# Attention-phase source gathers on the GpSimd queue: look-ahead depth, reuse of the node work area, and placement of the output scatters

A Trainium2 kernel in raw Bass, reviewed for correctness before it was run.

## The reference

~~~python
import numpy as np
import jax
import jax.numpy as jnp
def _softmax(x, axis=-1):
    return jax.nn.softmax(x, axis=axis)
def _gelu(x):
    return jax.nn.gelu(x, approximate=True)
def _silu(x):
    return jax.nn.silu(x)
def _sigmoid(x):
    return jax.nn.sigmoid(x)
def _layernorm(x, axis=-1, eps=1e-05):
    m = jnp.mean(x, axis=axis, keepdims=True)
    v = jnp.var(x, axis=axis, keepdims=True)
    return (x - m) / jnp.sqrt(v + eps)
def _scatter_add(tgt, idx, src, axis=0):
    return tgt.at[idx].add(src)
def _segment_sum(src, seg, n):
    return jax.ops.segment_sum(src, seg, n)
kernel_name = 'mk_gnn_resnorm_d2_gnn_r32_a7576c'
def setup_inputs(seed: int=0):
    np.random.seed(seed)
    _w = jnp.asarray
    def _rec_inputs():
        import jax
        import jax.numpy as jnp
        _gk = jax.random.key(seed)
        x = -0.0001006 + 1 * jax.random.normal(jax.random.fold_in(_gk, 1), (50000, 96), jnp.float32)
        src = jax.random.randint(jax.random.fold_in(_gk, 2), (25000,), 0, 50000, jnp.int32)
        dst = jax.random.randint(jax.random.fold_in(_gk, 3), (25000,), 0, 50000, jnp.int32)
        _o = jnp.argsort(dst, stable=True)
        src = src[_o]
        dst = dst[_o]
        edge_attr_32 = 0.000196303 + 1.00016 * jax.random.normal(jax.random.fold_in(_gk, 11), (25000, 32), jnp.float32)
        edge_attr_96 = 5.93493e-05 + 1.00006 * jax.random.normal(jax.random.fold_in(_gk, 12), (25000, 96), jnp.float32)
        return (x, src, dst, edge_attr_32, edge_attr_96)
    x, src, dst, edge_attr_32, edge_attr_96 = _rec_inputs()
    def _L0_gnn_setup():
        import jax, jax.numpy as jnp
        import numpy as np
        N, E = (50000, 25000)
        ND, ED = (96, 32)
        def _gelu(x):
            return jax.nn.gelu(x, approximate=False)
        key = jax.random.key(seed)
        ks = jax.random.split(key, 16)
        s = lambda fan_in: 1.0 / np.sqrt(fan_in)
        inp = {'x': jax.random.normal(ks[0], (N, ND), jnp.float32), 'edge_index': jax.random.randint(ks[1], (2, E), 0, N, jnp.int32), 'edge_attr': jax.random.normal(ks[2], (E, ED), jnp.float32), 'mW1': jax.random.uniform(ks[3], (ND + ED, ND), jnp.float32, -s(ND + ED), s(ND + ED)), 'mb1': jnp.zeros((ND,), jnp.float32), 'mW2': jax.random.uniform(ks[4], (ND, ND), jnp.float32, -s(ND), s(ND)), 'mb2': jnp.zeros((ND,), jnp.float32), 'gW1': jax.random.uniform(ks[5], (ND + ED, ND), jnp.float32, -s(ND + ED), s(ND + ED)), 'gb1': jnp.zeros((ND,), jnp.float32), 'gW2': jax.random.uniform(ks[6], (ND, 1), jnp.float32, -s(ND), s(ND)), 'gb2': jnp.zeros((1,), jnp.float32), 'uW1': jax.random.uniform(ks[7], (2 * ND, ND), jnp.float32, -s(2 * ND), s(2 * ND)), 'ub1': jnp.zeros((ND,), jnp.float32), 'uW2': jax.random.uniform(ks[8], (ND, ND), jnp.float32, -s(ND), s(ND)), 'ub2': jnp.zeros((ND,), jnp.float32), 'ln_g': jnp.ones((ND,), jnp.float32), 'ln_b': jnp.zeros((ND,), jnp.float32)}
        return inp
    _L0_gnn_all = _L0_gnn_setup()
    _L0_gnn_in = {k: v for k, v in _L0_gnn_all.items() if k in ('mW1', 'mb1', 'mW2', 'mb2', 'gW1', 'gb1', 'gW2', 'gb2', 'uW1', 'ub1', 'uW2', 'ub2', 'ln_g', 'ln_b')}
    del _L0_gnn_all
    def _L1_gnn_setup():
        import jax, jax.numpy as jnp
        import numpy as np
        N_NODES = 50000
        N_EDGES = 25000
        IN_DIM = 96
        NUM_HEADS = 8
        HEAD_DIM = IN_DIM // NUM_HEADS
        key = jax.random.key(seed)
        ks = jax.random.split(key, 11)
        s = 1.0 / np.sqrt(IN_DIM)
        return {'x': jax.random.normal(ks[0], (N_NODES, IN_DIM), dtype=jnp.float32), 'edge_index': jax.random.randint(ks[1], (2, N_EDGES), 0, N_NODES, dtype=jnp.int64), 'edge_attr': jax.random.normal(ks[2], (N_EDGES, IN_DIM), dtype=jnp.float32), 'Wq': jax.random.normal(ks[3], (IN_DIM, IN_DIM), dtype=jnp.float32) * s, 'bq': jax.random.normal(ks[4], (IN_DIM,), dtype=jnp.float32) * s, 'Wk': jax.random.normal(ks[5], (IN_DIM, IN_DIM), dtype=jnp.float32) * s, 'bk': jax.random.normal(ks[6], (IN_DIM,), dtype=jnp.float32) * s, 'We': jax.random.normal(ks[7], (IN_DIM, IN_DIM), dtype=jnp.float32) * s, 'be': jax.random.normal(ks[8], (IN_DIM,), dtype=jnp.float32) * s, 'Wv': jax.random.normal(ks[9], (IN_DIM, IN_DIM), dtype=jnp.float32) * s, 'bv': jax.random.normal(ks[10], (IN_DIM,), dtype=jnp.float32) * s}
    _L1_gnn_all = _L1_gnn_setup()
    _L1_gnn_in = {k: v for k, v in _L1_gnn_all.items() if k in ('Wq', 'bq', 'Wk', 'bk', 'We', 'be', 'Wv', 'bv')}
    del _L1_gnn_all
    return {'x': x, 'src': src, 'dst': dst, 'edge_attr_32': edge_attr_32, 'edge_attr_96': edge_attr_96, 'L0_gnn_mW1': _L0_gnn_in['mW1'], 'L0_gnn_mb1': _L0_gnn_in['mb1'], 'L0_gnn_mW2': _L0_gnn_in['mW2'], 'L0_gnn_mb2': _L0_gnn_in['mb2'], 'L0_gnn_gW1': _L0_gnn_in['gW1'], 'L0_gnn_gb1': _L0_gnn_in['gb1'], 'L0_gnn_gW2': _L0_gnn_in['gW2'], 'L0_gnn_gb2': _L0_gnn_in['gb2'], 'L0_gnn_uW1': _L0_gnn_in['uW1'], 'L0_gnn_ub1': _L0_gnn_in['ub1'], 'L0_gnn_uW2': _L0_gnn_in['uW2'], 'L0_gnn_ub2': _L0_gnn_in['ub2'], 'L0_gnn_ln_g': _L0_gnn_in['ln_g'], 'L0_gnn_ln_b': _L0_gnn_in['ln_b'], 'L1_gnn_Wq': _L1_gnn_in['Wq'], 'L1_gnn_bq': _L1_gnn_in['bq'], 'L1_gnn_Wk': _L1_gnn_in['Wk'], 'L1_gnn_bk': _L1_gnn_in['bk'], 'L1_gnn_We': _L1_gnn_in['We'], 'L1_gnn_be': _L1_gnn_in['be'], 'L1_gnn_Wv': _L1_gnn_in['Wv'], 'L1_gnn_bv': _L1_gnn_in['bv']}
def reference(x, src, dst, edge_attr_32, edge_attr_96, L0_gnn_mW1, L0_gnn_mb1, L0_gnn_mW2, L0_gnn_mb2, L0_gnn_gW1, L0_gnn_gb1, L0_gnn_gW2, L0_gnn_gb2, L0_gnn_uW1, L0_gnn_ub1, L0_gnn_uW2, L0_gnn_ub2, L0_gnn_ln_g, L0_gnn_ln_b, L1_gnn_Wq, L1_gnn_bq, L1_gnn_Wk, L1_gnn_bk, L1_gnn_We, L1_gnn_be, L1_gnn_Wv, L1_gnn_bv):
    import jax
    import jax.numpy as jnp
    def _L0_gnn_ref(x, edge_index, edge_attr, mW1, mb1, mW2, mb2, gW1, gb1, gW2, gb2, uW1, ub1, uW2, ub2, ln_g, ln_b):
        import jax, jax.numpy as jnp
        import numpy as np
        N, E = (50000, 25000)
        ND, ED = (96, 32)
        def _gelu(x):
            return jax.nn.gelu(x, approximate=False)
        src, dst = (edge_index[0], edge_index[1])
        edge_input = jnp.concatenate([x[src], edge_attr], axis=-1)
        messages = _gelu(edge_input @ mW1 + mb1) @ mW2 + mb2
        gates = jax.nn.sigmoid(_gelu(edge_input @ gW1 + gb1) @ gW2 + gb2)
        aggregated = jax.ops.segment_sum(messages * gates, dst, num_segments=x.shape[0])
        combined = jnp.concatenate([x, aggregated], axis=-1)
        update = _gelu(combined @ uW1 + ub1) @ uW2 + ub2
        h = x + update
        mu = jnp.mean(h, axis=-1, keepdims=True)
        var = jnp.mean(jnp.square(h - mu), axis=-1, keepdims=True)
        return (h - mu) * jax.lax.rsqrt(var + 1e-05) * ln_g + ln_b
    def _L1_gnn_ref(x, edge_index, edge_attr, Wq, bq, Wk, bk, We, be, Wv, bv):
        import jax, jax.numpy as jnp
        import numpy as np
        N_NODES = 50000
        N_EDGES = 25000
        IN_DIM = 96
        NUM_HEADS = 8
        HEAD_DIM = IN_DIM // NUM_HEADS
        N = x.shape[0]
        H, D = (NUM_HEADS, HEAD_DIM)
        Q_h = (x @ Wq + bq).reshape(N, H, D)
        K_h = (x @ Wk + bk).reshape(N, H, D)
        V_h = (x @ Wv + bv).reshape(N, H, D)
        E = (edge_attr @ We + be).reshape(-1, H, D)
        src_idx = edge_index[0]
        dst_idx = edge_index[1]
        src = K_h[src_idx]
        dest = Q_h[dst_idx]
        score = src * dest / jnp.sqrt(jnp.asarray(D, x.dtype))
        score = score * E
        score = jnp.exp(jnp.clip(score.sum(-1, keepdims=True), -5.0, 5.0))
        msg = V_h[src_idx] * score
        wV = jax.ops.segment_sum(msg, dst_idx, num_segments=N)
        Z = jax.ops.segment_sum(score, dst_idx, num_segments=N)
        h_out = wV / (Z + 1e-06)
        return h_out.reshape(N, H * D)
    edge_index = jnp.stack([src, dst])
    x = _layernorm(x + _L0_gnn_ref(x, edge_index, edge_attr_32, L0_gnn_mW1, L0_gnn_mb1, L0_gnn_mW2, L0_gnn_mb2, L0_gnn_gW1, L0_gnn_gb1, L0_gnn_gW2, L0_gnn_gb2, L0_gnn_uW1, L0_gnn_ub1, L0_gnn_uW2, L0_gnn_ub2, L0_gnn_ln_g, L0_gnn_ln_b), axis=-1)
    x = _layernorm(x + _L1_gnn_ref(x, edge_index, edge_attr_96, L1_gnn_Wq, L1_gnn_bq, L1_gnn_Wk, L1_gnn_bk, L1_gnn_We, L1_gnn_be, L1_gnn_Wv, L1_gnn_bv), axis=-1)
    return x
_drawn_inputs = setup_inputs
def setup_inputs(seed=0):
    import zlib
    import numpy as np
    out = dict(_drawn_inputs(seed))
    spreads = {'L0_gnn_mb1': (0.0, 2.0),
     'L0_gnn_mb2': (0.0, 2.0),
     'L0_gnn_gb1': (0.0, 2.0),
     'L0_gnn_ub1': (0.0, 0.439),
     'L0_gnn_ub2': (0.0, 0.1),
     'L0_gnn_ln_g': (1.0, 0.2),
     'L0_gnn_ln_b': (0.0, 0.1)}
    factors = {'edge_attr_32': 8.0,
     'L0_gnn_mW1': 8.0,
     'L0_gnn_mW2': 8.0,
     'L0_gnn_gW1': 8.0,
     'L0_gnn_gW2': 8.0,
     'L1_gnn_bq': 6.228,
     'L1_gnn_bk': 6.401,
     'L1_gnn_be': 5.57}
    for name, (base, spread) in spreads.items():
        noise = np.random.default_rng([zlib.crc32(name.encode()), seed]).standard_normal(out[name].shape)
        drawn = base * np.exp(spread * noise) if base else spread * noise
        out[name] = jnp.asarray(drawn.astype(out[name].dtype))
    for name, factor in factors.items():
        out[name] = (out[name] * factor).astype(out[name].dtype)
    return out
~~~

## The kernel before

This version passed the check below.

Parts that the change does not touch are left out, as marked.

~~~python
from contextlib import ExitStack
import numpy as np
import concourse.bass as bass
from concourse import mybir
P = 128
N, E, D, DE = 50000, 25000, 96, 32
HEADS = 8
HD = D // HEADS
DH = D + HEADS
EJ = 4
EROWS = P * EJ
EGROUPS = -(-E // EROWS)
EFULL = EGROUPS - 1
ETAIL = E - EFULL * EROWS
ETAIL_J, ETAIL_P = ETAIL // P, ETAIL % P
ETILES = EGROUPS * EJ
TQ = 96
TFULL, TTAIL = E // P, E % P
NJ = 8
NROWS = P * NJ
NGROUPS = -(-N // NROWS)
ZJ = 10
ZSTEPS = -(-N // (P * ZJ))
XSLOTS = 4
AHEAD = 24
EDGE_LEAD, LEAD, LEAD_LATER, BEHIND = 8, 4, 2, 7
EA_FROM = (0, 1, 5, 16, 27, 38, EGROUPS)
NEEDS = 4
GTURNS = 4
FAR = 1 << 20
BANK = 512
MAGIC = 0x5F3759DF
EPS = 1e-5
F32 = mybir.dt.float32
I32 = mybir.dt.int32
ALU = mybir.AluOpType
ACT = mybir.ActivationFunctionType
assert TTAIL == ZSTEPS
assert EGROUPS == NGROUPS and 2 * TQ < TFULL < ETILES and ETAIL_P
assert BEHIND > LEAD and AHEAD > LEAD
def per_slot(i, slots=2):
    return 16 * (i // slots + 1)
def of_group(g, turns=2):
    return 16 * EJ * (g // turns + 1)
def build(nc, x, src, dst, ea32, ea96, mW1, mb1, mW2, mb2, gW1, gb1, gW2, gb2, uW1, ub1, uW2, ub2,
          ln_g, ln_b, Wq, bq, Wk, bk, We, be, Wv, bv, ident_c, heads_c, spare_c, bounds_c, out):
    with ExitStack() as ctx:
        def sb(name, shape, dt=F32):
            return ctx.enter_context(nc.sbuf_tensor(name, shape, dt))
        def sem(name):
            return ctx.enter_context(nc.semaphore(name))
        agg_d = nc.dram_tensor("agg_d", [ZSTEPS * P * ZJ, D], F32).ap()
        x1_d = agg_d[0:N, :]
        cont_d = nc.dram_tensor("cont_d", [1, EGROUPS * EROWS + EJ], F32).ap()
        ident = sb("ident", [P, P])
        heads = sb("heads", [D, DH])
        mW1s, gW1s = sb("mW1s", [P, D]), sb("gW1s", [P, D])
        mW2s, gW2c, gW2s = sb("mW2s", [D + 1, D]), sb("gW2c", [D, 1]), sb("gW2s", [D, D])
        uW1x, uW1a, uW2s = sb("uW1x", [D, D]), sb("uW1a", [D, D]), sb("uW2s", [D + 1, D])
        mW2T, mU = sb("mW2T", [D, D + 1]), sb("mU", [D + 1, D])
        centre = sb("centre", [D, D])
        uW2m = sb("uW2m", [D + 1, 2])
        Wqs, Wks, Wes, Wvs = sb("Wqs", [D, D]), sb("Wks", [D, D]), sb("Wes", [D, D]), sb("Wvs", [D, DH])
        mb1s, gb1s, gb2s, ub1s = (sb(n, [D, 1]) for n in ("mb1s", "gb1s", "gb2s", "ub1s"))
        bqs, bks, bes, bvs = sb("bqs", [D, 1]), sb("bks", [D, 1]), sb("bes", [D, 1]), sb("bvs", [DH, 1])
        lng, lnb = sb("lng", [P, D]), sb("lnb", [P, D])
        zeros = sb("zeros", [P, ZJ * D])
        src_i = sb("src_i", [P, EGROUPS, EJ], I32)
        group_dst = sb("group_dst", [1, EGROUPS + 1])
        starts_ends = sb("starts_ends", [1, 2, NGROUPS])
        ones, beside = sb("ones", [NGROUPS, NGROUPS]), sb("beside", [NGROUPS, 2])
        reached = sb("reached", [NGROUPS, 2, EGROUPS])
        bounds = sb("bounds", [1, 2, NGROUPS], I32)
        pairs = sb("pairs", [1, 2, 2, EGROUPS], I32)
        need = sb("need", [1, 2, 2, EGROUPS], I32)
        need_agg, need_x1 = need[:, :, 0, :], need[:, :, 1, :]
        put_at = sb("put_at", [P, EGROUPS, EJ], I32)
        spare, spare_f = sb("spare", [P, EGROUPS, EJ], I32), sb("spare_f", [P, EGROUPS, EJ])
        dst_at = sb("dst_at", [P, EGROUPS, EJ], I32)
        wide = sb("wide", [P, EGROUPS * EJ, D + DE])
        rows = wide[:, :, 0:D]
        x_in = sb("x_in", [P, XSLOTS, NJ * D])
        tile_rows = x_in[0:TQ, :, :].rearrange("q s f -> q (s f)").rearrange("q (n h p) -> q n h p", h=3, p=P)
        src_r, dst_r, next_r = (tile_rows[:, n].bitcast(I32) for n in range(3))
        src_f, dst_f, same_f, put_f = (tile_rows[:, n] for n in range(3, 7))
        nT = sb("nT", [D + 1, 2, NJ * P])
        node_work = sb("node_work", [P, 6, 2, NJ * D])
        hg, xb, y, agg_in, x1o, oo = (node_work[:, k, :, :] for k in range(6))
        bn = sb("bn", [P, 2, NJ, 6])
        mean, mdif, sqs, nv = (sb(n, [P, k, NJ]) for n, k in (("mean", 1), ("mdif", 2), ("sqs", 2), ("nv", 3)))
        nvar, nroot, nhalf = sb("nvar", [P, 3, NJ]), sb("nroot", [P, 3, NJ]), sb("nhalf", [P, 3, NJ])
        nscale, nshift = sb("nscale", [P, 2, 3, NJ]), sb("nshift", [P, 2, NJ])
        einT = sb("einT", [P, 2, EROWS])
        xT = einT[0:D, :, :]
        hidden = [sb(n, [DH, EROWS]) for n in ("hidden0", "hidden1", "hidden2", "hidden3")]
        gm, gg, gate = (t[0:D, :] for t in hidden[0:3])
        gm1 = hidden[0][0:D + 1, :]
        mask = sb("mask", [DH, 2, EROWS])
        seg = sb("seg", [DH, 2, EROWS])
        ahead = node_work[:, :, :, :].rearrange("p k s f -> p (k s f)").rearrange("p (r j f) -> p r j f", j=EJ, f=D)
        ea = sb("ea", [P, 2, EJ, D])
        kS, kq, kqe = (t[0:D, :] for t in hidden[0:3])
        clip = hidden[3]
        score = sb("score", [DH, EROWS])
        yc = sb("yc", [P, 2, EJ, D])
        zr = sb("zr", [P, 2, EJ, HEADS])
        cbn = sb("cbn", [P, EJ, 6])
        csum, cdif, csqs, cv = (sb(n, [P, EJ]) for n in ("csum", "cdif", "csqs", "cv"))
        cvar, croot, chalf = sb("cvar", [P, EJ]), sb("croot", [P, EJ]), sb("chalf", [P, EJ])
        cscale, cshift = sb("cscale", [P, 2, EJ]), sb("cshift", [P, 2, EJ])
        ps = ctx.enter_context(nc.psum_tensor("ps", [P, 8, BANK], F32))
        spread_ends, spread_next, spread_cols = ps[0:NGROUPS, 4, 0:NGROUPS], ps[0:EGROUPS, 4, 64:64 + EGROUPS], ps[0:NGROUPS, 4, 128:130]
        counts = ps[0:1, 4, 192:192 + 2 * EGROUPS].rearrange("a (k g) -> a k g", k=2)
        def two_banks(b):
            return ps[:, b:b + 2, 0:EJ * D]
        nTf = nT[0:D, :, :].rearrange("p s c -> p (s c)")
        opT = [[nTf[:, 0:512], nTf[:, 512:1024], nTf[:, 1024:1536]],
               [nTf[:, 1536:2048], einT[0:D, 0, :], einT[0:D, 1, :]]]
        pads_set = sem("pads_set")
        edge_weights_loaded = sem("edge_weights_loaded")
        weights_loaded, index_loaded = sem("weights_loaded"), sem("index_loaded")
        first_loaded, src_loaded, ident_loaded = sem("first_loaded"), sem("src_loaded"), sem("ident_loaded")
        group_loaded = sem("group_loaded")
        src_cast, src_turned, src_made = sem("src_cast"), sem("src_turned"), sem("src_made")
        dst_cast, put_cast, dst_turned = sem("dst_cast"), sem("put_cast"), sem("dst_turned")
        centre_step = sem("centre_step")
        index_made, same_made, cont_stored = sem("index_made"), sem("same_made"), sem("cont_stored")
        needs_step, needs_made, spread, counted = sem("needs_step"), sem("needs_made"), sem("spread"), sem("counted")
        weights_made, zeros_stored = sem("weights_made"), sem("zeros_stored")
        xs_gathered = [sem(f"xs_gathered{t}") for t in range(GTURNS)]
        ea32_loaded = [sem(f"ea32_loaded{k}") for k in range(len(EA_FROM) - 1)]
        ein_turned, einT_copied = sem("ein_turned"), sem("einT_copied")
        hidden_summed, gelu_done = sem("hidden_summed"), sem("gelu_done")
        message_summed, gate_summed = sem("message_summed"), sem("gate_summed")
        tanh_done, gated = sem("tanh_done"), sem("gated")
        mask_loaded = [sem("mask_loaded0"), sem("mask_loaded1")]
        scanned, agg_summed, agg_copied = sem("scanned"), sem("agg_summed"), sem("agg_copied")
        agg_added = [sem("agg_added0"), sem("agg_added1")]
        agg_loaded = [sem("agg_loaded0"), sem("agg_loaded1")]
        x_loaded = [sem(f"x_loaded{s}") for s in range(XSLOTS)]
        x_turned, xT_copied, node_summed = sem("x_turned"), sem("xT_copied"), sem("node_summed")
        x_centred = sem("x_centred")
        node_gelu, update_summed = sem("node_gelu"), sem("update_summed")
        hg_made, xb_made, y_made = sem("hg_made"), sem("xb_made"), sem("y_made")
        stats_step, root_step, norms_ready = sem("stats_step"), sem("root_step"), sem("norms_ready")
        h_measured, y_measured = sem("h_measured"), sem("y_measured")
        x1_made, out_made = sem("x1_made"), sem("out_made")
        x1_stored = [sem("x1_stored0"), sem("x1_stored1")]
        out_stored = [sem("out_stored0"), sem("out_stored1")]
        xd_gathered = [sem(f"xd_gathered{t}") for t in range(3)]
        x1s_gathered = [sem(f"x1s_gathered{t}") for t in range(GTURNS)]
        ea_loaded = [sem("ea_loaded0"), sem("ea_loaded1")]
        cmask_loaded = [sem("cmask_loaded0"), sem("cmask_loaded1")]
        ops_turned, opsT_copied = sem("ops_turned"), sem("opsT_copied")
        k_summed, q_summed, e_summed, v_summed = (sem(n) for n in ("k_summed", "q_summed", "e_summed", "v_summed"))
        k_biased, kq_made, kqe_made = sem("k_biased"), sem("kq_made"), sem("kqe_made")
        heads_summed, clipped, score_made = sem("heads_summed"), sem("clipped"), sem("score_made")
        weighed, cscanned, seg_turned = sem("weighed"), sem("cscanned"), sem("seg_turned")
        z_step, hc_made, yc_made = sem("z_step"), sem("hc_made"), sem("yc_made")
        cstats_step, croot_step, cnorm_ready = sem("cstats_step"), sem("croot_step"), sem("cnorm_ready")
        fin_made = sem("fin_made")
        lnb_placed, folded = sem("lnb_placed"), sem("folded")
        spare_loaded, spare_cast = sem("spare_loaded"), sem("spare_cast")
        out_scattered = [sem(f"out_scattered{t}") for t in range(GTURNS)]
        edge_weights = [(mW1s[:], mW1), (gW1s[:], gW1), (mW2s[0:D, :], mW2), (gW2c[:], gW2), (uW1a[:], uW1[D:2 * D, :])]
# ... lines 166 to 168 left out
        EDGE_WEIGHTS = 16 * (len(edge_weights) + len(edge_biases) + 2)
        WEIGHTS = 16 * (len(weights) + len(biases) + 6)
# ... lines 171 to 177 left out
        def _(sp):
            def tile_load(to, of, base, landed):
                sp.dma_start(to[:, 1, :], of[base + TQ * P:base + 2 * TQ * P].rearrange("(q p) -> q p", p=P)).then_inc(landed, 16)
                sp.dma_start(to[0:TFULL - 2 * TQ, 2, :], of[base + 2 * TQ * P:base + TFULL * P].rearrange("(q p) -> q p", p=P)).then_inc(landed, 16)
                sp.dma_start(to[TFULL - 2 * TQ:TFULL - 2 * TQ + 1, 2, 0:TTAIL - base], of[base + TFULL * P:E].rearrange("(a p) -> a p", a=1)).then_inc(landed, 16)
            for j in range(EJ):
                sp.dma_start(src_i[:, 0, j:j + 1], src[j * P:(j + 1) * P].rearrange("(p a) -> p a", a=1)).then_inc(group_loaded, 16)
            sp.dma_start(src_r[:, 0, :], src[0:TQ * P].rearrange("(q p) -> q p", p=P)).then_inc(first_loaded, 16)
            sp.dma_start(dst_r[:, 0, :], dst[0:TQ * P].rearrange("(q p) -> q p", p=P)).then_inc(index_loaded, 16)
            sp.dma_start(next_r[:, 0, :], dst[1:TQ * P + 1].rearrange("(q p) -> q p", p=P)).then_inc(index_loaded, 16)
            sp.wait_ge(pads_set, 4)
            tile_load(src_r, src, 0, src_loaded)
            tile_load(dst_r, dst, 0, index_loaded)
            tile_load(next_r, dst, 1, index_loaded)
            sp.dma_start(bounds[:], bounds_c).then_inc(index_loaded, 16)
            sp.dma_start(spare[:], spare_c).then_inc(spare_loaded, 16)
            def edge_attributes(k):
                a, b = EA_FROM[k] * EJ, min(EA_FROM[k + 1] * EJ, TFULL)
                sp.dma_start(wide[:, a:b, D:D + DE], ea32[a * P:b * P, :].rearrange("(j p) f -> p j f", p=P)).then_inc(ea32_loaded[k], 16)
                if EA_FROM[k + 1] == EGROUPS:
                    sp.dma_start(wide[0:ETAIL_P, TFULL, D:D + DE], ea32[TFULL * P:E, :]).then_inc(ea32_loaded[k], 16)
            edge_attributes(0)
            edge_attributes(1)
            sp.wait_ge(same_made, 1)
            sp.wait_ge(pads_set, 5)
            sp.dma_start(cont_d[:, 0:1], zeros[0:1, 0:1]).then_inc(cont_stored, 16)
            sp.dma_start(cont_d[:, 1:1 + 2 * TQ * P].rearrange("a (h q p) -> (a q) h p", h=2, p=P), same_f[:, 0:2, :]).then_inc(cont_stored, 16)
            sp.dma_start(cont_d[:, 1 + 2 * TQ * P:1 + ETILES * P].rearrange("a (q p) -> (a q) p", p=P), same_f[0:ETILES - 2 * TQ, 2, :]).then_inc(cont_stored, 16)
            sp.wait_ge(cont_stored, 48)
            for g in range(EGROUPS):
                if g >= 2:
                    sp.wait_ge(scanned, g - 1)
                sp.dma_start(mask[0:D, g % 2, :], cont_d[:, g * EROWS:(g + 1) * EROWS].broadcast_to([D, EROWS])).then_inc(mask_loaded[g % 2], 16)
                if g < ZSTEPS:
                    sp.dma_start(agg_d[g * P * ZJ:(g + 1) * P * ZJ, :].rearrange("(p j) f -> p (j f)", j=ZJ), zeros[:]).then_inc(zeros_stored, 16)
                if 2 <= g < len(EA_FROM) - 1:
                    edge_attributes(g)
            sp.wait_ge(needs_made, 2)
            def update_step(i):
                s = i % 2
                if 5 <= i < NGROUPS + 5:
                    sp.wait_ge(x1_made, i - 4)
                    if i == NGROUPS + 4:
                        sp.wait_ge(x1_stored[s], slot_total(s))
                    sp.dma_start(node_rows(x1_d, i - 5), x1o[:, 1 - s, :]).then_inc(x1_stored[1 - s], 16)
                if 0 <= i + 3 < NGROUPS:
                    if i >= 1:
                        sp.wait_ge(xb_made, i)
                    sp.dma_start(x_in[:, (i + 3) % XSLOTS, :], node_rows(x, i + 3)).then_inc(x_loaded[(i + 3) % XSLOTS], 16)
                if 0 <= i + 2 < NGROUPS:
                    if i >= 0:
                        sp.wait_ge(node_summed, i + 1)
                    landed = [sp.value_load(need_agg[0:1, t, i + 2:i + 3], min_val=16 * EJ, max_val=EJ * slot_total(0)) for t in range(2)]
                    for t in range(2):
                        sp.wait_ge(agg_added[t], landed[t])
                    if i == -2:
                        sp.wait_ge(zeros_stored, 16 * ZSTEPS)
                    sp.dma_start(agg_in[:, s, :], node_rows(agg_d, i + 2)).then_inc(agg_loaded[s], 16)
                if i >= 6:
                    sp.wait_ge(out_made, i - 5)
                    if i == NGROUPS + 5:
                        sp.wait_ge(out_stored[1 - s], slot_total(1 - s))
                    sp.dma_start(node_rows(out, i - 6), oo[:, s, :]).then_inc(out_stored[s], 16)
            for i in range(-3, NGROUPS + 6):
                update_step(i)
            for g in range(EGROUPS):
                s = g % 2
                if g >= 2:
                    sp.wait_ge(ops_turned, (g - 1) * 3)
                if g == EFULL:
                    sp.dma_start(ea[:, s, 0:ETAIL_J, :], ea96[EFULL * EROWS:TFULL * P, :].rearrange("(j p) f -> p j f", p=P)).then_inc(ea_loaded[s], 16)
                    sp.dma_start(ea[0:ETAIL_P, s, ETAIL_J, :], ea96[TFULL * P:E, :]).then_inc(ea_loaded[s], 16)
                else:
                    sp.dma_start(ea[:, s, :, :], ea96[g * EROWS:(g + 1) * EROWS, :].rearrange("(j p) f -> p j f", p=P)).then_inc(ea_loaded[s], 16)
                if g >= 2:
                    sp.wait_ge(cscanned, g - 1)
                sp.dma_start(mask[:, s, :], cont_d[:, g * EROWS:(g + 1) * EROWS].broadcast_to([DH, EROWS])).then_inc(cmask_loaded[s], 16)
            for t in range(GTURNS):
                sp.wait_ge(out_scattered[t], of_group(EGROUPS - 1 - (EGROUPS - 1 - t) % GTURNS, GTURNS))
        @block.gpsimd
        def _(pool):
            def rows_at(index, g, j):
                return bass.IndirectOffsetOnAxis(ap=index[:, g, j:j + 1], axis=0)
            for g in range(EGROUPS):
                if g == 0:
                    pool.wait_ge(group_loaded, 16 * EJ)
                if g == 1:
                    pool.wait_ge(src_made, 1)
                if g == TQ // EJ:
                    pool.wait_ge(src_made, 2)
                if g >= GTURNS:
                    pool.wait_ge(xs_gathered[g % GTURNS], of_group(g - GTURNS, GTURNS))
                if g >= EDGE_LEAD:
                    pool.wait_ge(einT_copied, g - EDGE_LEAD + 1)
                for j in range(EJ):
                    pool.indirect_dma_start(rows[:, g * EJ + j, :], None, x, rows_at(src_i, g, j)).then_inc(xs_gathered[g % GTURNS], 16)
            pool.wait_ge(index_made, 2)
            pool.wait_ge(zeros_stored, 16 * ZSTEPS)
            for g in range(EGROUPS):
                pool.wait_ge(agg_copied, g + 1)
                if g >= 2:
                    pool.wait_ge(agg_added[g % 2], of_group(g - 2))
                for j in range(EJ):
                    pool.indirect_dma_start(agg_d, rows_at(put_at, g, j), rows[:, g * EJ + j, :], None).then_inc(agg_added[g % 2], 16)
            def needs_from(g):
                ahead_of = min(NEEDS, EGROUPS - g)
                _, values = nc.values_load_multi_w_load_instructions(need_x1[0:1, :, g:g + ahead_of], engines=[mybir.EngineType.Pool], min_val=16, max_val=slot_total(0))
                return [values[k::ahead_of] for k in range(ahead_of)]
            pool.wait_ge(needs_made, 2)
            needs = needs_from(0)
            for g in range(EGROUPS):
                pool.wait_ge(agg_added[g % 2], of_group(g))
                if g >= 3:
                    pool.wait_ge(xd_gathered[g % 3], of_group(g - 3, 3))
                for s in range(2):
                    pool.wait_ge(x1_stored[s], needs[g % NEEDS][s])
                for j in range(EJ):
                    pool.indirect_dma_start(rows[:, g * EJ + j, :], None, x1_d, rows_at(dst_at, g, j)).then_inc(xd_gathered[g % 3], 16)
                    if j == 0 and (g + 1) % NEEDS == 0 and g + 1 < EGROUPS:
                        needs = needs_from(g + 1)
            for s in range(2):
                pool.wait_ge(x1_stored[s], slot_total(s))
            def gather_src(g):
                if g >= GTURNS:
                    pool.wait_ge(x1s_gathered[g % GTURNS], of_group(g - GTURNS, GTURNS))
                lead = LEAD if g < 2 * BEHIND else LEAD_LATER
                if g >= lead:
                    pool.wait_ge(ops_turned, 3 * (g - lead) + 1)
                for j in range(EJ):
                    pool.indirect_dma_start(ahead[:, g % AHEAD, j, :], None, x1_d, rows_at(src_i, g, j)).then_inc(x1s_gathered[g % GTURNS], 16)
            def scatter_out(g):
                if g >= GTURNS:
                    pool.wait_ge(out_scattered[g % GTURNS], of_group(g - GTURNS, GTURNS))
                pool.wait_ge(fin_made, g + 1)
                for j in range(EJ):
                    pool.indirect_dma_start(out, rows_at(put_at, g, j), rows[:, g * EJ + j, :], None,
                                            bounds_check=N - 1, oob_is_err=False).then_inc(out_scattered[g % GTURNS], 16)
            for g in range(EGROUPS + BEHIND):
                if g < EGROUPS:
                    gather_src(g)
                if g == BEHIND:
                    for s in range(2):
                        pool.wait_ge(out_stored[s], slot_total(s))
                if g >= BEHIND:
                    scatter_out(g - BEHIND)
            for t in range(GTURNS):
                pool.wait_ge(out_scattered[t], of_group(EGROUPS - 1 - (EGROUPS - 1 - t) % GTURNS, GTURNS))
        @block.tensor
        def _(pe):
            def turn(to, of, last=None):
                mmx = pe.transpose(to, of, ident[:, :])
                if last is not None:
                    mmx.then_inc(last, 1)
            def turn_tiles(at, of, parts, last):
                for h in parts:
                    n = min(TQ, ETILES - h * TQ)
                    m = pe.transpose(at[:, h * TQ:h * TQ + n], of[0:n, h, :], ident[0:n, 0:n])
                m.then_inc(last, 1)
            pe.wait_ge(ident_loaded, 16)
            pe.wait_ge(src_cast, 1)
            turn_tiles(ps[:, 7, :], src_f, (0,), src_turned)
            pe.wait_ge(src_cast, 2)
            turn_tiles(ps[:, 7, :], src_f, (1, 2), src_turned)
            pe.wait_ge(dst_cast, 1)
            turn_tiles(ps[:, 6, 0:ETILES], dst_f, (0, 1, 2), dst_turned)
            pe.wait_ge(put_cast, 1)
            turn_tiles(ps[:, 5, 0:ETILES], put_f, (0, 1, 2), dst_turned)
            pe.wait_ge(needs_step, 4)
            pe.matmul(spread_ends, ones[0:1, :], starts_ends[0:1, 0, :], start=True, stop=True)
            pe.matmul(spread_next, ones[0:1, :], group_dst[0:1, 1:], start=True, stop=True)
            pe.matmul(spread_cols[:, 0:1], group_dst[0:1, 0:EGROUPS], ident[0:1, 0:1], start=True, stop=True)
            pe.matmul(spread_cols[:, 1:2], starts_ends[0:1, 1, :], ident[0:1, 0:1], start=True, stop=True).then_inc(spread, 1)
            pe.wait_ge(needs_step, 7)
            pe.matmul(counts.rearrange("a k g -> a (k g)"), ones[:, 0:1], reached[:, :, :].rearrange("p k g -> p (k g)"), start=True, stop=True).then_inc(counted, 1)
            pe.wait_ge(edge_weights_loaded, EDGE_WEIGHTS)
            pe.wait_ge(weights_made, 4)
            pe.transpose(ps[0:D, 3, 0:D + 1], mW2s[:, :], ident[0:D + 1, 0:D + 1]).then_inc(folded, 1)
            pe.wait_ge(folded, 2)
            pe.matmul(ps[0:D + 1, 2, 0:D], mW2T[:, :], uW1a[:, :], start=True, stop=True).then_inc(folded, 1)
            pe.wait_ge(folded, 4)
            def edge_step(i):
                s = i % 2
                if 0 <= i < EGROUPS:
                    pe.wait_ge(einT_copied, i + 1)
                    pe.matmul(ps[0:D, 2, :], mW1s[:, :], einT[:, s, :], start=True, stop=True).then_inc(hidden_summed, 1)
                    pe.matmul(ps[0:D, 3, :], gW1s[:, :], einT[:, s, :], start=True, stop=True).then_inc(hidden_summed, 1)
                if i + 1 < EGROUPS:
                    pe.wait_ge(xs_gathered[(i + 1) % GTURNS], of_group(i + 1, GTURNS))
                    if i + 1 in EA_FROM:
                        k = EA_FROM.index(i + 1)
                        pe.wait_ge(ea32_loaded[k], 16 if EA_FROM[k + 1] < EGROUPS else 32)
                    for j in range(EJ):
                        turn(ps[:, 1 - s, j * P:(j + 1) * P], wide[:, (i + 1) * EJ + j, :], ein_turned if j == EJ - 1 else None)
                if 0 <= i < EGROUPS:
                    pe.wait_ge(gelu_done, i * 2 + 1)
                    if i >= 1:
                        pe.wait_ge(scanned, i)
                    if i == 0:
                        pe.wait_ge(needs_step, 9)
                    pe.matmul(ps[0:D, 4, :], mU[:, :], gm1[:, :], start=True, stop=True).then_inc(message_summed, 1)
                    pe.wait_ge(gelu_done, i * 2 + 2)
                    if i == 0:
                        pe.wait_ge(index_made, 2)
                        pe.wait_ge(src_made, 2)
                    pe.matmul(ps[0:D, 5, :], gW2s[:, :], gg[:, :], start=True, stop=True).then_inc(gate_summed, 1)
                if i >= 1:
                    pe.wait_ge(scanned, i)
                    for j in range(EJ):
                        m = pe.transpose(ps[:, 6 + (1 - s), j * D:(j + 1) * D], seg[0:D, 1 - s, j * P:(j + 1) * P], ident[0:D, 0:D])
                    m.then_inc(agg_summed, 1)
            for i in range(-1, EGROUPS + 1):
                edge_step(i)
            pe.wait_ge(weights_loaded, WEIGHTS)
            pe.wait_ge(weights_made, 7)
            pe.wait_ge(einT_copied, EGROUPS)
            pe.wait_ge(gelu_done, 2 * EGROUPS)
            pe.wait_ge(scanned, EGROUPS)
            pe.wait_ge(tanh_done, EGROUPS)
            pe.wait_ge(agg_copied, EGROUPS)
            pe.wait_ge(lnb_placed, 2)
            def update_step(i):
                s, t = i % 2, (i + 1) % XSLOTS
                if i + 1 < NGROUPS:
                    pe.wait_ge(x_loaded[t], per_slot(i + 1, XSLOTS))
                    for j in range(NJ):
                        turn(ps[0:D, j // 4, (j % 4) * P:(j % 4 + 1) * P], x_in[:, t, j * D:(j + 1) * D],
                             x_turned if j == NJ - 1 else None)
                if i >= 0:
                    pe.wait_ge(node_gelu, i + 1)
                    for j in range(NJ):
                        m = pe.matmul(ps[:, 4 + 2 * s + j // 4, (j % 4) * D:(j % 4 + 1) * D],
                                      nT[:, s, j * P:(j + 1) * P], uW2s[:, :], start=False, stop=j % 4 == 3)
                    m.then_inc(update_summed, 1)
                if i + 1 < NGROUPS:
                    pe.wait_ge(agg_loaded[1 - s], per_slot(i + 1))
                    for j in range(NJ):
                        pe.matmul(ps[0:D, 2 + j // 4, (j % 4) * P:(j % 4 + 1) * P], agg_in[:, 1 - s, j * D:(j + 1) * D],
                                  ident[:, :], start=j % 4 == 0, stop=False, is_transpose=True)
                    pe.wait_ge(xT_copied, i + 2)
                    for b in range(2):
                        m = pe.matmul(ps[0:D, 2 + b, :], uW1x[:, :], xT[:, b, :], start=False, stop=True)
                    m.then_inc(node_summed, 1)
                    if i >= 1:
                        pe.wait_ge(hg_made, i)
                    for j in range(NJ):
                        m = pe.matmul(ps[:, 4 + 2 * (1 - s) + j // 4, (j % 4) * D:(j % 4 + 1) * D],
                                      xT[:, j // 4, (j % 4) * P:(j % 4 + 1) * P], centre[:, :], start=j % 4 == 0, stop=False)
                    m.then_inc(x_centred, 1)
            for i in range(-1, NGROUPS):
                update_step(i)
            pe.wait_ge(node_gelu, NGROUPS)
            pe.wait_ge(hg_made, NGROUPS)
            def sum_heads(i):
                if 0 <= i < EGROUPS:
                    pe.wait_ge(kqe_made, i + 1)
                    pe.matmul(ps[0:DH, 5, :], heads[:, :], kqe[:, :], start=True, stop=True).then_inc(heads_summed, 1)
            def attend_step(i):
                s = i % 2
                if 0 <= i < EGROUPS:
                    pe.wait_ge(opsT_copied, i * 3 + 3)
                    xsT, xdT, eaT = opT[s]
                    pe.matmul(ps[0:D, 3, :], Wks[:, :], xsT, start=True, stop=True).then_inc(k_summed, 1)
                    pe.matmul(ps[0:D, 4, :], Wqs[:, :], xdT, start=True, stop=True).then_inc(q_summed, 1)
                    if i >= 1:
                        pe.wait_ge(clipped, i)
                    pe.matmul(ps[0:D, 5, :], Wes[:, :], eaT, start=True, stop=True).then_inc(e_summed, 1)
                    if i >= 1:
                        pe.wait_ge(cscanned, i)
                    pe.matmul(ps[0:DH, 6, :], Wvs[:, :], xsT, start=True, stop=True).then_inc(v_summed, 1)
                if i >= 1:
# ... lines 448 to 451 left out
                if i + 1 < EGROUPS:
                    n = i + 1
                    pe.wait_ge(x1s_gathered[n % GTURNS], of_group(n, GTURNS))
                    for j in range(EJ):
                        turn(ps[0:D, 0, j * P:(j + 1) * P], ahead[:, n % AHEAD, j, :], ops_turned if j == EJ - 1 else None)
                    sum_heads(i)
                    pe.wait_ge(xd_gathered[n % 3], of_group(n, 3))
                    for j in range(EJ):
                        turn(ps[0:D, 1, j * P:(j + 1) * P], rows[:, n * EJ + j, :], ops_turned if j == EJ - 1 else None)
                    pe.wait_ge(ea_loaded[n % 2], per_slot(n) + (0 if n < EFULL else 16))
                    for j in range(EJ):
                        turn(ps[0:D, 2, j * P:(j + 1) * P], ea[:, n % 2, j, :], ops_turned if j == EJ - 1 else None)
                else:
                    sum_heads(i)
            for i in range(-1, EGROUPS + 1):
                attend_step(i)
        @block.scalar
        def _(act):
# ... lines 470 to 540 left out
            def attend_step(i):
# ... lines 542 to 551 left out
                if i + 1 < EGROUPS:
                    for b in range(3):
                        act.wait_ge(ops_turned, i * 3 + 4 + b)
                        act.activation(opT[1 - s][b], ps[0:D, b, :], ACT.Copy).then_inc(opsT_copied, 1)
                if 0 <= i < EGROUPS:
# ... lines 557 to 563 left out
        def _(dve):
# ... lines 565 to 631 left out
            def edge_step(i):
                s = i % 2
                if i < EGROUPS:
# ... lines 635 to 637 left out
                    dve.wait_ge(mask_loaded[s], per_slot(i))
                    before = seg[0:D, 1 - s, EROWS - 1:EROWS] if i >= 1 else 0.0
                    dve.tensor_tensor_scan(seg[0:D, s, :], mask[0:D, s, :], ps[0:D, 4, :], before, ALU.mult, ALU.add).then_inc(scanned, 1)
                if i >= 1:
# ... lines 642 to 655 left out
            def norm_op(k, apart, squares, var, with_eps, guess, half, done, base, root=None):
# ... lines 657 to 670 left out
                elif k % 3 == 0:
                    ins = dve.tensor_tensor(half, half, with_eps, ALU.mult)
                else:
                    ins = dve.scalar_tensor_tensor(guess if root is None else root, half, 1.5, guess, ALU.add, ALU.mult)
                ins.then_inc(done, 1)
            for t, value in ((bn, 1.0), (nv, 1.0), (mdif, 0.0), (sqs, 1.0), (mean, 0.0)):
                dve.memset(t[:], value).then_inc(stats_step, 1)
            dve.wait_ge(stats_step, 5)
            NORM_OPS = 14
            NSTEPS = NORM_OPS + 5
# ... lines 681 to 683 left out
            def update_step(i):
# ... lines 685 to 729 left out
                def scales(k):
                    if k == 0:
                        dve.wait_ge(root_step, done)
                        dve.scalar_tensor_tensor(nshift[:, s, :], mean[:, 0, :], -1.0, nscale[:, s, 1, :], ALU.mult, ALU.mult).then_inc(norms_ready, 1)
                        dve.tensor_tensor(nv[:, 2, :], nv[:, 1, :], nscale[:, s, 1, :], ALU.mult).then_inc(root_step, 1)
                    else:
                        dve.wait_ge(root_step, done + 1)
                        dve.tensor_tensor(nv[:, 2, :], nv[:, 2, :], nscale[:, s, 1, :], ALU.mult).then_inc(root_step, 1)
                if with_y:
                    dve.wait_ge(y_made, i - 1)
                for j in range(NJ):
# ... lines 741 to 744 left out
                    if draining:
                        norm(NJ + j) if j < 6 else scales(j - 6)
                    elif j < 3:
                        norm(NJ + 3 + j)
                    elif j < 5:
                        scales(j - 3)
                if with_y:
                    dve.wait_ge(y_measured, i - 1)
                else:
                    if i < NGROUPS:
                        dve.wait_ge(h_measured, i + 1)
# ... lines 756 to 762 left out
            def attend_step(i):
# ... lines 764 to 826 left out
                if with_edges:
                    dve.wait_ge(weighed, i + 1)
                    dve.wait_ge(cmask_loaded[s], per_slot(i))
                    before = seg[:, 1 - s, EROWS - 1:EROWS] if i >= 1 else 0.0
                    dve.tensor_tensor_scan(seg[:, s, :], mask[:, s, :], ps[0:DH, 6, :], before, ALU.mult, ALU.add).then_inc(cscanned, 1)
                if with_norm:
# ... lines 833 to 840 left out
_ORDER = ["x", "src", "dst", "edge_attr_32", "edge_attr_96"] + [
# ... lines 842 to 853 left out
def kernel(**inputs):
# ... lines 855 to 858 left out
    args = [nc.dram_tensor(n, a.shape, mybir.dt.from_np(a.dtype), kind="ExternalInput").ap() for n, a in arrays.items()]
    out = nc.dram_tensor("out", [N, D], F32, kind="ExternalOutput").ap()
# ... lines 861 to 863 left out
~~~

## The change

The node arrays of the update phase (`node_work`) are reused in the attention phase as a 24-place ring, `ahead`, for gathered source rows. This version lets the gathers run up to 22 groups ahead of the transposes instead of 4 and then 2. It holds back only before place 20, where the ring reaches the `oo` buffers that the output stores still read. The output scatters move behind all the gathers, so a scatter's wait on `fin_made` no longer sits between two gathers in the GpSimd queue.

~~~diff
--- before.py
+++ after.py
@@ -22,9 +22,9 @@
 ZJ = 10
 ZSTEPS = -(-N // (P * ZJ))
 XSLOTS = 4
 AHEAD = 24
-EDGE_LEAD, LEAD, LEAD_LATER, BEHIND = 8, 4, 2, 7
+EDGE_LEAD, LEAD, NODE_PLACES = 8, 22, 20
 EA_FROM = (0, 1, 5, 16, 27, 38, EGROUPS)
 NEEDS = 4
 GTURNS = 4
 FAR = 1 << 20
@@ -36,9 +36,9 @@
 ALU = mybir.AluOpType
 ACT = mybir.ActivationFunctionType
 assert TTAIL == ZSTEPS
 assert EGROUPS == NGROUPS and 2 * TQ < TFULL < ETILES and ETAIL_P
-assert BEHIND > LEAD and AHEAD > LEAD
+assert AHEAD > LEAD and NODE_PLACES < AHEAD
 def per_slot(i, slots=2):
     return 16 * (i // slots + 1)
 def of_group(g, turns=2):
     return 16 * EJ * (g // turns + 1)
@@ -299,11 +299,10 @@
                 pool.wait_ge(x1_stored[s], slot_total(s))
             def gather_src(g):
                 if g >= GTURNS:
                     pool.wait_ge(x1s_gathered[g % GTURNS], of_group(g - GTURNS, GTURNS))
-                lead = LEAD if g < 2 * BEHIND else LEAD_LATER
-                if g >= lead:
-                    pool.wait_ge(ops_turned, 3 * (g - lead) + 1)
+                if g >= LEAD:
+                    pool.wait_ge(ops_turned, 3 * (g - LEAD) + 1)
                 for j in range(EJ):
                     pool.indirect_dma_start(ahead[:, g % AHEAD, j, :], None, x1_d, rows_at(src_i, g, j)).then_inc(x1s_gathered[g % GTURNS], 16)
             def scatter_out(g):
                 if g >= GTURNS:
@@ -311,16 +310,15 @@
                 pool.wait_ge(fin_made, g + 1)
                 for j in range(EJ):
                     pool.indirect_dma_start(out, rows_at(put_at, g, j), rows[:, g * EJ + j, :], None,
                                             bounds_check=N - 1, oob_is_err=False).then_inc(out_scattered[g % GTURNS], 16)
-            for g in range(EGROUPS + BEHIND):
-                if g < EGROUPS:
-                    gather_src(g)
-                if g == BEHIND:
+            for g in range(EGROUPS):
+                if g == NODE_PLACES:
                     for s in range(2):
                         pool.wait_ge(out_stored[s], slot_total(s))
-                if g >= BEHIND:
-                    scatter_out(g - BEHIND)
+                gather_src(g)
+            for g in range(EGROUPS):
+                scatter_out(g)
             for t in range(GTURNS):
                 pool.wait_ge(out_scattered[t], of_group(EGROUPS - 1 - (EGROUPS - 1 - t) % GTURNS, GTURNS))
         @block.tensor
         def _(pe):
~~~

## The check

The check is the build for the chip, then a run in the instruction-level simulator with its race detector on. The run must end, and the outputs must be finite and agree with the reference within bounds. The ways it can end:

A. it passes
B. a data race: two accesses to the same memory (SBUF, PSUM or DRAM) that nothing orders, a PSUM bank conflict among them
C. a semaphore race: a wait that different increments can meet, or an increment or clear that is not ordered with a wait and can change what the wait sees
D. deadlock or hang: instructions wait on each other for ever, whether the build finds the cycle, the simulator stops, or the run times out
E. NaN or inf turns up in an output or on the way
F. wrong values: finite, but they differ from the reference by more than the check allows
G. a read of memory that was never written or still holds another tile's data, or an access out of bounds
H. the build refuses the kernel: no space, an operand or instruction that the hardware rules do not allow, or a check of the builder such as low-precision accumulation
I. the chip stops the program with an error

## The review, before the run

**Ring layout.** `node_work` is [P, 6, 2, 768]. One `ahead` place is EJ·D = 384 floats, so each of the six arrays covers four places: `hg` 0–3, `xb` 4–7, `y` 8–11, `agg_in` 12–15, `x1o` 16–19, `oo` 20–23.

**What the old order protected.** The old loop issued `gather_src(0)` to `gather_src(7)`, then waited for `out_stored` at `g == BEHIND`. Only `hg` and `xb` were overwritten before all output stores had landed. The new loop waits at `g == NODE_PLACES`, so `y`, `agg_in` and `x1o` are overwritten with only `x1_stored` behind them.

**`x1o`, the least trusted place.**
- `x1_stored` at its total proves that the DMA reads of `x1o` are over, and through `x1_made` that everything leading to x1 of group 48 is done. It says nothing about later compute readers of `x1o`.
- `nscale` has three scales per parity and `nshift` only one shift. `scales` forms `nv[:, 2, :]` as the y variance times the y scale twice, which is the variance of x1. Its root is therefore the scale of the second norm, and with x1 already centred `oo` is x1 times that scale. The maker of `oo` must then read `x1o`; that code is left out, so this is inferred.
- That root needs another pass of norm steps after the y scale exists, so `oo` of a group follows its x1. SP agrees: step i stores x1 of group i-5 and `out` of group i-6.
- At i = 53 SP waits `x1_made` ≥ 49 and stores x1 of group 48. By then it has only waited `out_made` ≥ 47, at i = 52. The waits for 48 and 49 come after that store is issued.
- `x1_stored` can therefore be complete while `oo` of group 48 is still being made from `x1o[:, 0]` (places 16–17). The same may hold for group 47 and `x1o[:, 1]` (places 18–19).
- For g = 16..19 `gather_src` waits only on `x1s_gathered`, the queue's own earlier gathers. The `ops_turned` wait starts at g = 22. No chain from `out_made` ≥ 48 or ≥ 49 reaches the writes of places 16–19.
- Some 64 indirect DMAs precede place 16, so the read probably finishes first in time and values would be right. That is distance, not order; a detector that follows semaphores would report it.

**`y` and `agg_in`.** These are safe if x1 is the last reader. The `agg_in` transposes lead through `node_summed` to y and then `x1_made`. If `oo` were made from `y` instead, places 8–11 would have the same hole.

**`oo`.** Safe: g = 20 waits for both `out_stored` totals, which cover its maker and its stores.

**Ring reuse.** Gather g overwrites group g-24, while the wait `3 * (g - LEAD) + 1` proves that the transposes of group g-22 are done. Safe.

**Semaphores.** `x1s_gathered[g % 4]` is complete for g-4 before g is issued, so PE's wait on `of_group(n, GTURNS)` is met by one group's 4×16 only. The `out_scattered` and `fin_made` counts are unchanged.

**Deadlock.** Gathers wait on PE, PE waits on earlier gathers and on the ACT/DVE chain. `rows` has a place for every edge tile, and no shown consumer other than pool and SP at the end waits on scatters. Delaying the scatters closes no visible cycle.

**Scatter against the direct output stores.** The `out_stored` wait is in the first loop, before every scatter. Safe.

**Shapes, indices, numerics.** Unchanged. At most four groups of gathers are in flight, as before.

**What would clear it.** It would pass if `oo` used neither `x1o` nor `y`, for instance by scaling a copy in place, or if the detector judged only by overlap in time.

A 20%, B 71%, C 2%, D 2%, E 1%, F 2%, G 1%, H 1%, I 0%.

Forecast: B.

## The result

The version failed with a data race.

~~~text
RaceCondition: Single-core race (core 0)
WRITE(node_work) without proper synchronization with prior op READ(node_work) which is Activation instruction #1096, but this WRITE is only synchronized with Activation instructions through #1087. The current op is SDMA packets on SWDGE queue 0 (qPoolDynamic) engines 0,1,2,3,4,5,6,7,8,9,10,11,12,13,14,15 (#652 on engine 0).
Prior Instruction I-12071 : ACT Activation wait:S[x1_made]>=49 out=[dt.float32@node_work_set+7680:[[9216, 128], [1, 96]]] in=[dt.float32@node_work_set+6144:[[9216, 128], [1, 96]], 0, dt.float32@nscale_set+16:[[48, 128], [1, 1]], 0] func=ActivationFunctionType.Identity 
Current Instruction I-5038 :  PL DMACopy out=[dt.float32@node_work_set+6144:[[9216, 128], [1, 96]]] in=[dt.float32@agg_d_set:[[96, 50000], [1, 96]], dt.int32@src_i_set+64:[[196, 128], [1, 1]], R[Pool_last_index_5036]] queue=qPoolDynamic mode=Copy oob_is_err=True cce_op=AluOpType.bypass single_packet=False ant_dge_precooked=False  update:S[x1s_gathered0]+=16
~~~

## The repair

A later version passed the same check. Against the failing version:

~~~diff
--- before.py
+++ after.py
@@ -17,19 +17,19 @@
 TQ = 96
 TFULL, TTAIL = E // P, E % P
 NJ = 8
 NROWS = P * NJ
 NGROUPS = -(-N // NROWS)
 ZJ = 10
 ZSTEPS = -(-N // (P * ZJ))
 XSLOTS = 4
 AHEAD = 24
-EDGE_LEAD, LEAD, NODE_PLACES = 8, 22, 20
+EDGE_LEAD, LEAD, NODE_PLACES = 8, 22, 16
 EA_FROM = (0, 1, 5, 16, 27, 38, EGROUPS)
 NEEDS = 4
 GTURNS = 4
 FAR = 1 << 20
 BANK = 512
 MAGIC = 0x5F3759DF
 EPS = 1e-5
 F32 = mybir.dt.float32
 I32 = mybir.dt.int32
~~~

## Why

**What the message names.** `node_work` has 6·2·768 = 9216 floats per partition, so each of its six arrays takes 1536.

- The write goes to offset 6144 = 4·1536. That is the start of `x1o` with slot 0.
- It is also 16·384, the start of place 16 in `ahead`, since one place is EJ·D = 384 floats.
- Its index is read at `src_i` offset 64 = 16·EJ, and it updates `x1s_gathered0`. So it is `gather_src(16)` with j = 0.
- The earlier read is an Activation from offset 6144 to 7680 = 5·1536, that is from `x1o[:, 0]` to `oo[:, 0]`. It waits for `x1_made` ≥ 49.
- Its scale is `nscale` at offset 16 = 2·NJ, which is `nscale[:, 0, 2, 0]`. So `oo` is made from `x1o`. NGROUPS is 49, so a count of 49 in `x1_made` belongs to the last group, 48, which has slot 0.

**Why nothing orders them.** SP stores x1 of group i-5 at step i, after `sp.wait_ge(x1_made, i - 4)`. At i = 53 that wait asks for 49, the same value that the Activation waits for. The store and the Activation are therefore two separate consequences of one event. Both read `x1o[:, 0]`.

Pool waits on `x1_stored[s]` before the gathers, and so learns that the store's read is over. It learns nothing about the Activation's read. SP had waited only for `out_made` ≥ 47, at i = 52, when it issued that store. It waits for 48 later in step 53 and for 49 at step 54.

In the gather loop, g = 16 waits only on `x1s_gathered[g % GTURNS]`, the queue's own gathers of group 12. The `ops_turned` wait starts at g = LEAD = 22, and the `out_stored` wait stood at `g == NODE_PLACES` with NODE_PLACES = 20. That protected `oo` (places 20–23) and put no such wait before `x1o` (places 16–19). The checker says so: Activation #1096 is the reader, and the write is ordered only behind Activation instructions through #1087.

The old loop waited for `out_stored` at `g == BEHIND`, that is at 7, when only places 0–7 had been touched.

**The repair.** One number changes: NODE_PLACES goes from 20 to 16. The wait `pool.wait_ge(out_stored[s], slot_total(s))` now stands before `gather_src(16)`, the first gather that touches `x1o`. The last output store is issued after `sp.wait_ge(out_made, i - 5)`, which asks for 49 at i = 54. A complete `out_stored` therefore follows the making of every `oo`, and with it the reads of `x1o` that this making needs.

This is a real ordering edge, so it cures the fault and does not merely quiet the check. The price is that at most 16 gather groups, where it was 20, can be issued before the output stores are done. The other names on the changed line, EDGE_LEAD and LEAD, keep their values. The order of gathers and scatters stays as in the failing version, so the repair shows that moving the scatters behind the gathers was not at fault.

The assertion `NODE_PLACES < AHEAD` holds for 20 and for 16 alike, so it could not tell the two apart.

**What stays open.** The report names one pair, the read for group 48. Whether places 18–19 (`x1o[:, 1]`, group 47) were also unordered is not shown. What Activation #1087 does is not shown either. The passing repair supports that places 0–15 (`hg`, `xb`, `y`, `agg_in`) are ordered well enough by `x1_stored`; the lines that read them are partly left out.

## On a chip

The chip has no ordering here either: the architecture overview in the Trainium skill says that engines run independently and that unsynchronised access to the same memory is a real hazard, so a late Activation could scale gathered rows and put wrong rows of group 48 into `out`. By the message the Activation waits for `x1_made` ≥ 49, while by the code gather 16 also comes after the x1 store and after the completed gathers of group 12, so the damage would need the Activation to be delayed past all of that. No run on a chip is shown.

## The review in hindsight

The review forecast B and named the right place. The deciding step was to split the ring by array and then ask of `x1o` who reads it last: `x1_stored` "says nothing about later compute readers of `x1o`". It then counted SP's steps and found that at i = 53 the store of group 48 is issued with only `out_made` ≥ 47 waited for.

The maker of `oo` is in lines left out above. The review inferred it from the three scales in `nscale` against one shift in `nshift`, and marked it as inferred. The message bears it out: the Activation reads `x1o[:, 0]` and takes its scale from `nscale[:, 0, 2, 0]`.

It also kept distance apart from order by noting that some 64 indirect DMAs precede place 16 and that a detector following semaphores would still report the write. The remark on group 47 was rightly left as a possibility; the report does not settle it.

## What to carry to other kernels

When a work area is reused under a new name, list every reader of each old array, the compute reads as well as the DMA stores, and check that a wait lies behind every one of them. The completion of a store proves that the store's own read is over; another engine released by the same semaphore value may still be reading the same bytes. When a guard wait is moved to a later trip, recount which places the earlier trips now write without it. A long run of work in between is not an order, and a race detector that follows semaphores can report it, as it did here.
